# A change to a kernel

A Trainium2 kernel in raw Bass. Each change is traced through the code before it is run; then its result is given, and at the end why.

## The inputs

From the reference program:

~~~python
kernel_name = 'mk_xattn_ffn_d1_seqx_r8_b7a7e5'
~~~

The reference program's inputs, by name, type and shape:

~~~text
x: float32 [4, 256, 256]
ctx_1024: float32 [4, 256, 128]
L0_xattn_in_proj_w: float32 [256, 128]
L0_xattn_conv_w: float32 [256, 1, 4]
L0_xattn_conv_b: float32 [256]
L0_xattn_x_proj_w: float32 [40, 256]
L0_xattn_dt_proj_w: float32 [256, 8]
L0_xattn_dt_proj_b: float32 [256]
L0_xattn_A_log: float32 [256, 16]
L0_xattn_D: float32 [256]
L0_ffn_w1: float32 [1024, 256]
L0_ffn_b1: float32 [1024]
L0_ffn_ln_g: float32 [1024]
L0_ffn_ln_b: float32 [1024]
L0_ffn_w2: float32 [256, 1024]
L0_ffn_b2: float32 [256]
~~~

## The kernel

This version passes the check below. Parts that the changes do not touch are left out, as marked.

~~~python
from contextlib import ExitStack
import concourse.bass as bass
from concourse import mybir
F32 = mybir.dt.float32
BF16 = mybir.dt.bfloat16
I32 = mybir.dt.int32
ACT = mybir.ActivationFunctionType
ALU = mybir.AluOpType
AX = mybir.AxisListType
P = 128
NB, L, D = 4, 256, 256
DM = 128
NS, R, TAPS = 16, 8, 4
HID = 1024
HALVES = D // P
SG = 4
GROUPS = NS // SG
UPB = HALVES * GROUPS
UNITS = NB * UPB
UW = SG * L
RING = 4
TPB = L // P
TILES = NB * TPB
KB = HID // P
HSLOTS = 4
EPS = 1e-5
LEVELS = 127.0
ROUND = 12582912.0
SMALL_E = 2.0 ** -8
C_CONV, C_CB, C_DTB, C_D, C_A = 0, TAPS, TAPS + 1, TAPS + 2, TAPS + 3
CH = C_A + NS
XM = 2 * NS + R
def schedule():
    vec, act, pool, pe = {}, {}, {}, {}
    def put(table, at, *work):
        table.setdefault(at, []).append(work)
    for b in range(1, NB):
        a = UPB * (b - 1)
        put(pe, a, "xdbl", b)
        put(act, a, "copy_xd", b)
        put(pe, a + 1, "dtraw", b)
        put(act, a + 1, "dt_bias", b)
        put(vec, a + 1, "dt_neg", b)
        put(act, a + 2, "dt_exp", b)
        put(pool, a + 2, "dt_series", b)
        put(vec, a + 3, "dt_mask", b)
        put(vec, a + 3, "dt_sum", b)
    for b in (2, 3):
        put(act, b - 1, "copy_xs", b)
        put(vec, b, "conv", b)
    put(act, 4, "silu_u", 2)
    put(act, 4, "silu_u", 3)
    put(act, 5, "weights", 0)
    put(act, 6, "weights", 1)
    put(vec, 6, "weights", 0)
    put(vec, 7, "weights", 1)
    for b in range(NB):
# ... lines 58 to 60 left out
            put(pe, e + 1, "turn_y", 2 * b + h)
            put(vec, e + 2, "x1", 2 * b + h)
        e = UPB * (b + 1)
        put(vec, e + 2, "ln1", b)
        put(pool, e + 2, "root1", b)
        put(vec, e + 3, "quant1", b)
        put(pool, e + 3, "add_b2", b)
        put(pe, e + 3, "turn_q1", b)
        put(act, e + 3, "copy_q1", b)
        for i in range(TPB):
            t = TPB * b + i
            put(pe, e + 4, "mm1", t)
            put(act, e + 5, "silu", t)
            put(vec, e + 6 + i, "bn2", t)
            put(pool, e + 6 + i, "root2a", t)
            put(act, e + 7 + i, "norm", t)
            put(vec, e + 7 + i, "gain", t)
            put(pool, e + 7 + i, "shift", t)
            put(vec, e + 8 + i, "amax2", t)
            put(act, e + 8 + i, "square", t)
            put(pool, e + 9 + i, "root2b", t)
            put(vec, e + 9 + i, "scales2", t)
            put(act, e + 9 + i, "scale2", t)
            put(pool, e + 10 + i, "quant2", t)
            put(pe, e + 10 + i, "turn_q2", t)
            put(act, e + 10 + i, "copy_q2", t)
            put(pe, e + 11 + i, "mm2", t)
            put(vec, e + 12 + i, "res", t)
        for i in range(TPB):
            put(act, e + 5, "gelu", TPB * b + i)
    for works in vec.values():
        works.sort(key=lambda w: w[0] != "gate")
    return vec, act, pool, pe, UNITS + 16
def mixer_ffn(nc, x, ctxT, inwT, xprojT, dtpT, chan, w1T, w2T, rows, ident, spread, out):
    vec_at, act_at, pool_at, pe_at, END = schedule()
    with ExitStack() as ctx:
        def sb(name, shape, dt=F32):
            return ctx.enter_context(nc.sbuf_tensor(name, shape, dt))
        def sem(name):
            return ctx.enter_context(nc.semaphore(name))
        x_nat = sb("x_nat", [P, HALVES, NB, D])
        siluz = sb("siluz", [P, HALVES, NB, L])
        ctx_sb = sb("ctx_sb", [P, NB * L])
# ... lines 104 to 106 left out
        chan_sb = sb("chan_sb", [P, HALVES, CH])
        id_f = sb("id_f", [P, P])
        id_b = sb("id_b", [P, P], BF16)
        ones = sb("ones", [P, P])
        xs = sb("xs", [P, HALVES, L])
        cv = sb("cv", [P, HALVES, NB, L])
        u = cv
        dt = sb("dt", [P, HALVES, NB, L])
# ... lines 115 to 123 left out
        w1q = sb("w1q", [P, HALVES, HID], BF16)
        w2q = sb("w2q", [P, KB, D], BF16)
        rows_sb = sb("rows_sb", [P, 3 * HID + D])
        w_raw = sb("w_raw", [P, 2, 2048])
# ... lines 128 to 135 left out
        res = sb("res", [P, 2, D])
        stats = sb("stats", [P, 8 + 2 + 4, 6])
        zmv = sb("zmv", [P, HALVES * NB, 2])
        zr = sb("zr", [P, 4, HALVES * NB])
# ... lines 140 to 145 left out
        wabs = sb("wabs", [P, 2])
        wmean = sb("wmean", [P, 2, 2])
        m_half = sb("m_half", [P, 8])
        ps = ctx.enter_context(nc.psum_tensor("ps", [P, 8 * 512], F32))
        def bank(n, k=1):
            return ps[:, n * 512:(n + k) * 512]
        yacc = bank(0)[:, 0:L]
        head = bank(1)
        mm2, yT = bank(2)[:, 0:D], bank(2)[:, D:2 * D]
        tq = bank(3).bitcast(BF16)
        mm1 = [bank(4, 2), bank(6, 2)]
        xin = [bank(1), bank(7), bank(4), bank(5)]
        in_ctx, in_inw, in_chan, in_x, in_proj, in_dtp, in_id, in_w1, in_w2, in_rows = (
            sem("in_" + n) for n in ("ctx", "inw", "chan", "x", "proj", "dtp", "id", "w1", "w2", "rows"))
        spread_out = sem("spread_out")
        bc_in = [sem(f"bc_in{g}") for g in range(GROUPS)]
        out_done = [sem("out_done_even"), sem("out_done_odd")]
        consts_set, zeros_set, id_cast = sem("consts_set"), sem("zeros_set"), sem("id_cast")
        z_stats, z_aggr, z_small, z_ready = sem("z_stats"), sem("z_aggr"), sem("z_small"), sem("z_ready")
        expA_done, negA_ready = sem("expA_done"), sem("negA_ready")
        wabs_done, wsum_ready, wmean_step = sem("wabs_done"), sem("wsum_ready"), sem("wmean_step")
        w_scaled, w_clip = sem("w_scaled"), sem("w_clip")
        xin_ready, xs_copied, conv_step, u_ready = sem("xin_ready"), sem("xs_copied"), sem("conv_step"), sem("u_ready")
        xdbl_ready, xd_copied, dtraw_ready = sem("xdbl_ready"), sem("xd_copied"), sem("dtraw_ready")
        dt_v, dt_negd, dt_e, dt_ln = sem("dt_v"), sem("dt_negd"), sem("dt_e"), sem("dt_ln")
        dt_ser, dt_step, dt_cp = sem("dt_ser"), sem("dt_step"), sem("dt_cp")
# ... lines 172 to 184 left out
        def where(k):
            return k // UPB, k // GROUPS % HALVES, k % GROUPS
        block = ctx.enter_context(nc.Block())
        @block.sync
        def _(sp):
            sp.dma_start(ctx_sb[:, :], ctxT).then_inc(in_ctx, 16)
            sp.dma_start(chan_sb[:, :, :], chan).then_inc(in_chan, 16)
            for h in range(HALVES):
                sp.dma_start(x_nat[:, h], x[:, h * P:(h + 1) * P, :].rearrange("b p d -> p b d")).then_inc(in_x, 16)
            sp.dma_start(w_raw[:, 0].rearrange("p (k n) -> p k n", k=HALVES),
                         w1T.rearrange("(k p) n -> p k n", p=P)).then_inc(in_w1, 16)
            sp.dma_start(w_raw[:, 1].rearrange("p (k n) -> p k n", k=KB),
                         w2T.rearrange("(k p) n -> p k n", p=P)).then_inc(in_w2, 16)
            def store(t):
                sp.wait_ge(res_done, t + 1)
                sp.dma_start(out[t // TPB, t % TPB * P:(t % TPB + 1) * P, :], res[:, t % 2, :])\
                    .then_inc(out_done[t % 2], 16)
            for b in range(NB):
                sp.wait_ge(xd_copied, b + 1)
                sp.dma_start(spread[b], xd[0:2 * NS, b, :]).then_inc(spread_out, 16)
                sp.wait_ge(spread_out, 16 * (b + 1))
                for g in range(GROUPS):
                    if b:
                        last = UPB * b - GROUPS + g
                        sp.wait_ge(dbu_done, last + 1)
                        sp.wait_ge(prod_done, last + 1)
                    sp.dma_start(bc[:, g].rearrange("p a s l -> p (a s l)"),
                                 spread[b, 2 * SG * g:2 * SG * (g + 1), :].rearrange("s l -> (s l)").partition_broadcast(P))\
                        .then_inc(bc_in[g], 16)
                if b == 0:
                    sp.dma_start(rows_sb[:, :], rows.partition_broadcast(P)).then_inc(in_rows, 16)
                if b >= 2:
                    for i in range(TPB):
                        store(TPB * (b - 2) + i)
            for t in range(TPB * (NB - 2), TILES):
                store(t)
            for s in out_done:
                sp.wait_ge(s, 16 * TILES // 2)
        @block.tensor
        def _(pe):
            turned, made = [0], [0]
            pe.wait_ge(in_ctx, 16)
            pe.wait_ge(in_inw, 16)
            for b in range(NB):
                for h in range(HALVES):
                    mm = nc.tensor.matmul(xin[b][:, h * L:(h + 1) * L], inw_sb[:, h * P:(h + 1) * P],
                                          ctx_sb[:, b * L:(b + 1) * L], start=True, stop=True)
                mm.then_inc(xin_ready, 1)
            def xdbl(b):
                if b == 0:
                    pe.wait_ge(in_proj, 16)
                    pe.wait_ge(xs_copied, 1)
                else:
                    pe.wait_ge(dt_v, HALVES * b)
                pe.wait_ge(u_ready, b + 1)
                for h in range(HALVES):
                    mm = nc.tensor.matmul(head[0:XM, 0:L], xproj_sb[:, h, :], u[:, h, b, :], start=h == 0, stop=h == 1)
                mm.then_inc(xdbl_ready, 1)
            def dtraw(b):
                if b == 0:
                    pe.wait_ge(in_dtp, 16)
                pe.wait_ge(xd_copied, b + 1)
                for h in range(HALVES):
                    mm = nc.tensor.matmul(head[:, h * L:(h + 1) * L], dtp_sb[2 * NS:XM, h * P:(h + 1) * P],
                                          xd[2 * NS:XM, b, :], start=True, stop=True)
                mm.then_inc(dtraw_ready, 1)
            def sum_states(k):
                b, h, ng = where(k)
                if ng == 0 and k:
                    pe.wait_ge(gate_step, 2 * (k // GROUPS) - 1)
                pe.wait_ge(prod_done, k + 1)
                for i in range(SG):
                    mm = nc.tensor.matmul(yacc, id_f[:, :], st[:, k % RING, i * L:(i + 1) * L],
                                          start=ng == 0 and i == 0, stop=ng == GROUPS - 1 and i == SG - 1)
                mm.then_inc(summed, 1)
            def turn_y(g):
                pe.wait_ge(gate_step, 2 * g + 2)
                if g:
                    pe.wait_ge(x1_half, g)
                if made[0]:
                    pe.wait_ge(res_done, made[0])
                for i in range(TPB):
                    mm = nc.tensor.transpose(yT[:, i * P:(i + 1) * P], yg[:, g % 2, i * P:(i + 1) * P], id_f[:, :])
                mm.then_inc(y_turned, 1)
                turned[0] = g + 1
            def turn_q1(b):
                pe.wait_ge(q1_done, b + 1)
                if b == 0:
# ... lines 273 to 281 left out
            def do_mm1(t):
# ... lines 283 to 285 left out
                if t == 0:
                    pe.wait_ge(in_rows, 16)
                    pe.wait_ge(w_clip, 4)
                    pe.wait_ge(xs_copied, NB)
                if b:
                    pe.wait_ge(silu_done, t - 1)
                for n in range(2):
# ... lines 293 to 296 left out
                mm.then_inc(mm1_done, 1)
            def turn_q2(t):
                pe.wait_ge(q2_done, t + 1)
                pe.wait_ge(q1T_done, made_q1[0])
# ... lines 301 to 313 left out
                mm.then_inc(mm2_done, 1)
                made[0] = t + 1
            made_q1, made_q2 = [0], [0]
            work = {"xdbl": xdbl, "dtraw": dtraw, "turn_y": turn_y, "turn_q1": turn_q1, "mm1": do_mm1,
                    "turn_q2": turn_q2, "mm2": do_mm2}
            xdbl(0)
            dtraw(0)
            pe.wait_ge(in_id, 16)
            pe.wait_ge(wabs_done, 2)
            pe.wait_ge(consts_set, 1)
            nc.tensor.matmul(bank(6)[:, 0:2], ones[:, :], wabs[:, :], start=True, stop=True).then_inc(wsum_ready, 1)
            for k in range(END):
                if 0 <= k - 1 < UNITS:
                    sum_states(k - 1)
# ... lines 328 to 330 left out
        def _(act):
            act.dma_start(inw_sb[:, :], inwT).then_inc(in_inw, 16)
            act.dma_start(xproj_sb[:, :, :], xprojT).then_inc(in_proj, 16)
            act.dma_start(dtp_sb[2 * NS:XM, :], dtpT).then_inc(in_dtp, 16)
            act.dma_start(id_f[:, :], ident).then_inc(in_id, 16)
            def copy_xs(b):
                act.wait_ge(xin_ready, b + 1)
                if b:
                    act.wait_ge(conv_step, 2 * TAPS * b)
                nc.scalar.activation(xs[:, :, :].rearrange("p h l -> p (h l)"), xin[b], ACT.Copy).then_inc(xs_copied, 1)
            def silu_u(b):
                act.wait_ge(conv_step, 2 * TAPS * (b + 1))
                nc.scalar.activation(u[:, :, b, :], cv[:, :, b, :], ACT.Silu).then_inc(u_ready, 1)
            def copy_xd(b):
                act.wait_ge(xdbl_ready, b + 1)
                nc.scalar.activation(xd[:, b, :], head[0:XM, 0:L], ACT.Copy).then_inc(xd_copied, 1)
            def dt_bias(b):
                act.wait_ge(dtraw_ready, b + 1)
                if b:
                    act.wait_ge(dt_step, 3 * b)
                for h in range(HALVES):
                    nc.scalar.activation(sp_v[:, h, :], head[:, h * L:(h + 1) * L], ACT.Identity,
                                         bias=chan_sb[:, h, C_DTB:C_DTB + 1]).then_inc(dt_v, 1)
            def dt_exp(b):
                act.wait_ge(dt_negd, b + 1)
                nc.scalar.activation(sp_e[:, :, :], sp_e[:, :, :], ACT.Exp).then_inc(dt_e, 1)
                act.wait_ge(dt_e, b + 1)
                nc.scalar.activation(sp_ln[:, :, :], sp_e[:, :, :], ACT.Ln, bias=1.0).then_inc(dt_ln, 1)
            def exps(k):
                b, h, ng = where(k)
                if k == 0:
                    act.wait_ge(negA_ready, 1)
                    act.wait_ge(zeros_set, 1)
                act.wait_ge(dt_step, 3 * b + 2)
                if k >= RING:
                    act.wait_ge(scanned, k - RING + 1)
                for i in range(SG):
                    n = SG * ng + i
                    e = nc.scalar.activation(dA[:, k % RING, i * L + 1:(i + 1) * L], dt[:, h, b, 1:L], ACT.Exp,
                                             scale=negA[:, h, n:n + 1])
                e.then_inc(exp_done, 1)
            def scale_weights(i):
                act.wait_ge(wmean_step, 3)
                nc.scalar.activation(w_raw[:, i], w_raw[:, i], ACT.Identity, bias=ROUND,
                                     scale=wmean[:, i, 1:2]).then_inc(w_scaled, 1)
            def copy_q1(b):
                act.wait_ge(q1_turned, b + 1)
                if b:
                    act.wait_ge(mm1_done, TPB * b)
                nc.scalar.activation(q1T[:, :, :, :].rearrange("p t h n -> p (t h n)"), tq[:, 0:TPB * HALVES * P],
                                     ACT.Copy).then_inc(q1T_done, 1)
            def silu(t):
                i = t % TPB
                act.wait_ge(mm1_done, t + 1)
                if t == 0:
                    act.wait_ge(w_clip, 4)
                if t >= HSLOTS:
                    act.wait_ge(q2_done, t - HSLOTS + 1)
                nc.scalar.activation(hid[:, t % HSLOTS], mm1[i], ACT.Silu, scale=sm1[:, 4, i:i + 1]).then_inc(silu_done, 1)
            def gelu(t):
                act.wait_ge(silu_done, t + 1)
                nc.scalar.activation(hid[:, t % HSLOTS], hid[:, t % HSLOTS], ACT.Gelu).then_inc(gelu_done, 1)
            def norm(t):
                act.wait_ge(root2a_step, 3 * t + 3)
                nc.scalar.activation(hid[:, t % HSLOTS], hid[:, t % HSLOTS], ACT.Identity, bias=sm2[:, t % 2, 2:3],
                                     scale=sm2[:, t % 2, 1:2]).then_inc(norm_done, 1)
            def square(t):
                act.wait_ge(shifted, t + 1)
                if t:
                    act.wait_ge(sq_done, t)
                if t >= 2:
                    act.wait_ge(root2b_step, 2 * (t - 2) + 1)
                nc.scalar.activation(junk[:, :], hid[:, t % HSLOTS], ACT.Square,
                                     accum_out=sm2[:, t % 2, 3:4]).then_inc(sq_done, 1)
            def scale2(t):
                act.wait_ge(sc2_step, 6 * t + 3)
                act.wait_ge(amax2_done, t + 1)
                nc.scalar.activation(hid[:, t % HSLOTS], hid[:, t % HSLOTS], ACT.Identity, bias=ROUND,
                                     scale=sm2[:, t % 2, 8:9]).then_inc(w_done, 1)
            def copy_q2(t):
                act.wait_ge(q2_turned, t + 1)
                if t >= 2:
                    act.wait_ge(mm2_done, t - 1)
                nc.scalar.activation(q2T[:, t % 2].rearrange("p k n -> p (k n)"), tq, ACT.Copy).then_inc(q2T_done, 1)
            work = {"copy_xs": copy_xs, "silu_u": silu_u, "copy_xd": copy_xd, "dt_bias": dt_bias, "dt_exp": dt_exp,
                    "weights": scale_weights, "copy_q1": copy_q1, "silu": silu, "gelu": gelu, "norm": norm,
                    "square": square, "scale2": scale2, "copy_q2": copy_q2}
            def silu_z(b):
                act.wait_ge(z_small, 4)
                for h in range(HALVES):
                    j = h * NB + b
                    nc.scalar.activation(siluz[:, h, b, :], x_nat[:, h, b, :], ACT.Silu,
                                         bias=zr[:, 3, j:j + 1], scale=zr[:, 1, j:j + 1]).then_inc(z_ready, 1)
            copy_xs(0)
            silu_u(0)
            copy_xs(1)
            copy_xd(0)
            silu_u(1)
            dt_bias(0)
            silu_z(0)
            silu_z(1)
            silu_z(2)
            silu_z(3)
            nc.scalar.preload_act_table_set("natural_log_exp_and_others")
            act.wait_ge(in_chan, 16)
            nc.scalar.activation(negA[:, :, :], chan_sb[:, :, C_A:CH], ACT.Exp).then_inc(expA_done, 1)
            dt_exp(0)
            exps(0)
            exps(1)
            exps(2)
            for i, s in enumerate((in_w1, in_w2)):
                act.wait_ge(s, 16)
                nc.scalar.activation((w1q if i == 0 else w2q)[:, :, :].rearrange("p k n -> p (k n)"), w_raw[:, i],
                                     ACT.Abs, accum_out=wabs[:, i:i + 1]).then_inc(wabs_done, 1)
            for k in range(END):
                if k + 3 < UNITS:
                    exps(k + 3)
# ... lines 448 to 450 left out
        def _(pool):
            ts, tt = nc.gpsimd.tensor_scalar, nc.gpsimd.tensor_tensor
            nc.gpsimd.memset(ones[:, :], 1.0)
            nc.gpsimd.memset(dA[:, :, :].rearrange("p r (s l) -> p (r s) l", l=L)[:, :, 0:1], 0.0).then_inc(zeros_set, 1)
            nc.gpsimd.memset(m_half[:, :], -0.5).then_inc(consts_set, 1)
            pool.wait_ge(z_aggr, HALVES * NB)
            pool.wait_ge(consts_set, 1)
            ts(zr[:, 0, :], zmv[:, :, 1], EPS, None, ALU.add).then_inc(z_small, 1)
            pool.wait_ge(z_small, 1)
            tt(zr[:, 1, :], zr[:, 0, :], m_half[:, :], ALU.pow).then_inc(z_small, 1)
            pool.wait_ge(z_small, 2)
            tt(zr[:, 2, :], zr[:, 1, :], zmv[:, :, 0], ALU.mult).then_inc(z_small, 1)
            pool.wait_ge(z_small, 3)
            ts(zr[:, 3, :], zr[:, 2, :], -1.0, None, ALU.mult).then_inc(z_small, 1)
            pool.wait_ge(expA_done, 1)
            ts(negA[:, :, :], negA[:, :, :], -1.0, None, ALU.mult).then_inc(negA_ready, 1)
            def dt_series(b):
                pool.wait_ge(dt_e, b + 1)
                if b:
                    pool.wait_ge(dt_step, 3 * b)
                ts(sp_ser[:, :, :], sp_e[:, :, :], -0.5, 1.0, ALU.mult, ALU.add).then_inc(dt_ser, 1)
                pool.wait_ge(dt_ser, 2 * b + 1)
                tt(sp_ser[:, :, :], sp_ser[:, :, :], sp_e[:, :, :], ALU.mult).then_inc(dt_ser, 1)
            def prod(k):
                b, h, ng = where(k)
                pool.wait_ge(bc_in[ng], 16 * (b + 1))
                pool.wait_ge(scanned, k + 1)
                s = st[:, k % RING, :]
                tt(s, s, bc[:, ng, 1].rearrange("p s l -> p (s l)"), ALU.mult).then_inc(prod_done, 1)
            def root1(b):
                pool.wait_ge(mv1_done, TPB * (b + 1))
                if b:
                    pool.wait_ge(sc1_step, 6 * b)
                ts(sm1[:, 0, :], mv1[:, :, 1], 1.0 + EPS, EPS * EPS, ALU.mult, ALU.add).then_inc(root1_step, 1)
                pool.wait_ge(root1_step, 2 * b + 1)
                tt(sm1[:, 1, :], sm1[:, 0, :], m_half[:, 0:TPB], ALU.pow).then_inc(root1_step, 1)
            def add_b2(b):
                pool.wait_ge(xc_done, TPB * (b + 1))
                if b == 0:
                    pool.wait_ge(in_rows, 16)
                tt(x_nat[:, :, b, :], x_nat[:, :, b, :],
                   rows_sb[:, 3 * HID:3 * HID + D].unsqueeze(1).to_broadcast([P, TPB, D]), ALU.add).then_inc(b2_added, 1)
            def root2a(t):
                s = sm2[:, t % 2, :]
                pool.wait_ge(mv2_done, t + 1)
                if t >= 2:
                    pool.wait_ge(norm_done, t - 1)
                ts(s[:, 0:1], mv2[:, t % 2, 1:2], EPS, None, ALU.add).then_inc(root2a_step, 1)
                pool.wait_ge(root2a_step, 3 * t + 1)
                tt(s[:, 1:2], s[:, 0:1], m_half[:, 0:1], ALU.pow).then_inc(root2a_step, 1)
                pool.wait_ge(root2a_step, 3 * t + 2)
                ts(s[:, 2:3], mv2[:, t % 2, 0:1], s[:, 1:2], -1.0, ALU.mult, ALU.mult).then_inc(root2a_step, 1)
            def shift(t):
                h = hid[:, t % HSLOTS]
                pool.wait_ge(gained, t + 1)
                tt(h, h, rows_sb[:, 2 * HID:3 * HID], ALU.add).then_inc(shifted, 1)
            def root2b(t):
                s = sm2[:, t % 2, :]
                pool.wait_ge(sq_done, t + 1)
                if t >= 2:
                    pool.wait_ge(sc2_step, 6 * (t - 1))
                ts(s[:, 4:5], s[:, 3:4], 1.0 / HID, EPS, ALU.mult, ALU.add).then_inc(root2b_step, 1)
                pool.wait_ge(root2b_step, 2 * t + 1)
                tt(s[:, 5:6], s[:, 4:5], m_half[:, 0:1], ALU.pow).then_inc(root2b_step, 1)
            def quant2(t):
                pool.wait_ge(w_done, t + 1)
                if t >= 2:
                    pool.wait_ge(q2_turned, t - 1)
                ts(q2[:, t % 2, :], hid[:, t % HSLOTS], 1.0, -ROUND, ALU.mult, ALU.add).then_inc(q2_done, 1)
            work = {"dt_series": dt_series, "root1": root1, "add_b2": add_b2, "root2a": root2a, "shift": shift,
                    "root2b": root2b, "quant2": quant2}
            dt_series(0)
            for k in range(END):
# ... lines 524 to 528 left out
        def _(dve):
            ts, tt, stt = nc.vector.tensor_scalar, nc.vector.tensor_tensor, nc.vector.scalar_tensor_tensor
            def conv(b):
                n = 2 * TAPS * b
                dve.wait_ge(xs_copied, b + 1)
                for s in range(TAPS):
                    for h in range(HALVES):
                        w = chan_sb[:, h, C_CONV + TAPS - 1 - s:C_CONV + TAPS - s]
                        o = cv[:, h, b, :]
                        if s == 0:
                            ins = ts(o, xs[:, h, :], w, chan_sb[:, h, C_CB:C_CB + 1], ALU.mult, ALU.add)
                        else:
                            dve.wait_ge(conv_step, n + 2 * (s - 1) + h + 1)
                            ins = stt(out=o[:, s:L], in0=xs[:, h, 0:L - s], scalar=w, in1=o[:, s:L],
                                      op0=ALU.mult, op1=ALU.add)
                        ins.then_inc(conv_step, 1)
            def dt_neg(b):
                dve.wait_ge(dt_v, HALVES * (b + 1))
                if b:
                    dve.wait_ge(dt_step, 3 * b)
                stt(out=sp_e[:, :, :], in0=sp_v[:, :, :], scalar=-1.0, in1=sp_v[:, :, :], op0=ALU.mult,
                    op1=ALU.min).then_inc(dt_negd, 1)
            def dt_mask(b):
                dve.wait_ge(dt_e, b + 1)
                ts(sp_mask[:, :, :], sp_e[:, :, :], SMALL_E, None, ALU.is_lt).then_inc(dt_step, 1)
            def dt_sum(b):
                dve.wait_ge(dt_step, 3 * b + 1)
                dve.wait_ge(dt_ln, b + 1)
                dve.wait_ge(dt_ser, 2 * b + 2)
                flat = "p h l -> p (h l)"
                nc.vector.copy_predicated(sp_ln[:, :, :].rearrange(flat), sp_mask[:, :, :].rearrange(flat).bitcast(I32),
                                          sp_ser[:, :, :].rearrange(flat)).then_inc(dt_cp, 1)
                dve.wait_ge(dt_cp, b + 1)
                stt(out=dt[:, :, b, :], in0=sp_v[:, :, :], scalar=0.0, in1=sp_ln[:, :, :], op0=ALU.max,
                    op1=ALU.add).then_inc(dt_step, 1)
                dve.wait_ge(dt_step, 3 * b + 2)
                tt(dtu[:, :, b, :], dt[:, :, b, :], u[:, :, b, :], ALU.mult).then_inc(dt_step, 1)
            def mult(k):
                b, h, ng = where(k)
                dve.wait_ge(bc_in[ng], 16 * (b + 1))
                if ng == 0 and h == 0:
                    dve.wait_ge(dt_step, 3 * b + 3)
                if k >= RING:
                    dve.wait_ge(scanned, k - RING + 1)
                tt(dBu[:, k % RING, :].rearrange("p (s l) -> p s l", s=SG),
                   dtu[:, h, b, :].unsqueeze(1).to_broadcast([P, SG, L]), bc[:, ng, 0], ALU.mult).then_inc(dbu_done, 1)
            def scan(k):
                dve.wait_ge(dbu_done, k + 1)
                dve.wait_ge(exp_done, k + 1)
                if k >= RING:
                    dve.wait_ge(summed, k - RING + 1)
                nc.vector.tensor_tensor_scan(st[:, k % RING, :], dA[:, k % RING, :], dBu[:, k % RING, :], 0.0,
                                             ALU.mult, ALU.add).then_inc(scanned, 1)
            def clip_weights(i):
                n = 2 * i
                q = (w1q if i == 0 else w2q)[:, :, :].rearrange("p k n -> p (k n)")
                dve.wait_ge(w_scaled, i + 1)
                ts(w_raw[:, i], w_raw[:, i], ROUND, -1.0, ALU.subtract, ALU.max).then_inc(w_clip, 1)
                dve.wait_ge(w_clip, n + 1)
                ts(q, w_raw[:, i], 1.0, None, ALU.min).then_inc(w_clip, 1)
# ... lines 589 to 599 left out
            def add_x1(g):
                b, h = g // 2, g % 2
                dve.wait_ge(y_turned, g + 1)
                tt(x_nat[:, :, b, h * P:(h + 1) * P], x_nat[:, :, b, h * P:(h + 1) * P],
                   yT.rearrange("p (t d) -> p t d", t=TPB), ALU.add).then_inc(x1_half, 1)
# ... lines 605 to 655 left out
            def gain(t):
                h = hid[:, t % HSLOTS]
                dve.wait_ge(norm_done, t + 1)
                tt(h, h, rows_sb[:, HID:2 * HID], ALU.mult).then_inc(gained, 1)
            def do_amax2(t):
                dve.wait_ge(shifted, t + 1)
                if t >= 2:
                    dve.wait_ge(sc2_step, 6 * (t - 1))
                nc.vector.tensor_reduce(am2[:, t % 2:t % 2 + 1], hid[:, t % HSLOTS], AX.X, ALU.max,
                                        apply_absolute_value=True).then_inc(amax2_done, 1)
            def scales2(t):
                n, s = 6 * t, [sm2[:, t % 2, j:j + 1] for j in range(12)]
                dve.wait_ge(amax2_done, t + 1)
                if t >= 2:
                    dve.wait_ge(w_done, t - 1)
                    dve.wait_ge(res_done, t - 1)
                ts(s[6], am2[:, t % 2:t % 2 + 1], 1.0 / LEVELS, None, ALU.mult).then_inc(sc2_step, 1)
                dve.wait_ge(sc2_step, n + 1)
                nc.vector.reciprocal(s[7], s[6]).then_inc(sc2_step, 1)
                dve.wait_ge(sc2_step, n + 2)
                dve.wait_ge(root2b_step, 2 * t + 2)
                stt(out=s[8], in0=s[5], scalar=LEVELS / EPS, in1=s[7], op0=ALU.mult, op1=ALU.min).then_inc(sc2_step, 1)
                tt(s[9], s[6], s[5], ALU.mult).then_inc(sc2_step, 1)
                dve.wait_ge(sc2_step, n + 4)
                ts(s[10], s[9], EPS / LEVELS, wmean[:, 1, 0:1], ALU.max, ALU.mult).then_inc(sc2_step, 1)
                dve.wait_ge(sc2_step, n + 5)
                dve.sem_inc(sc2_step, 1)
            def result(t):
# ... lines 684 to 687 left out
                    dve.wait_ge(out_done[t % 2], 16 * (t // 2))
                stt(out=res[:, t % 2, :], in0=mm2, scalar=sm2[:, t % 2, 10:11], in1=x_nat[:, i, b, :],
                    op0=ALU.mult, op1=ALU.add).then_inc(res_done, 1)
            dve.wait_ge(in_chan, 16)
            conv(0)
            conv(1)
            dve.wait_ge(in_x, 16 * HALVES)
            for j in range(HALVES * NB):
                nc.vector.bn_stats(stats[:, j, :], x_nat[:, j // NB, j % NB, :]).then_inc(z_stats, 1)
            for j in range(HALVES * NB):
                dve.wait_ge(z_stats, j + 1)
                nc.vector.bn_aggr(zmv[:, j, :], stats[:, j, :]).then_inc(z_aggr, 1)
            dt_neg(0)
            dve.wait_ge(in_id, 16)
            nc.vector.tensor_copy(id_b[:, :], id_f[:, :]).then_inc(id_cast, 1)
            dt_mask(0)
            dt_sum(0)
            mult(0)
            work = {"conv": conv, "dt_neg": dt_neg, "dt_mask": dt_mask, "dt_sum": dt_sum, "weights": clip_weights,
                    "gate": gate, "x1": add_x1, "ln1": ln1, "quant1": quant1, "bn2": bn2, "gain": gain,
                    "amax2": do_amax2, "scales2": scales2, "res": result}
            for k in range(END):
                if k + 1 < UNITS:
                    mult(k + 1)
                if k < UNITS:
                    scan(k)
                if k == 1:
                    dve.wait_ge(wsum_ready, 1)
                    for i in range(2):
                        ts(wmean[:, i, 0:1], bank(6)[:, i:i + 1], 1.0 / (HID * D), EPS, ALU.mult, ALU.max)\
                            .then_inc(wmean_step, 1)
                    dve.wait_ge(wmean_step, 2)
                    nc.vector.reciprocal(wmean[:, :, 1], wmean[:, :, 0]).then_inc(wmean_step, 1)
                for name, i in vec_at.get(k, []):
                    work[name](i)
def kernel(x, ctx_1024, L0_xattn_in_proj_w, L0_xattn_conv_w, L0_xattn_conv_b, L0_xattn_x_proj_w,
           L0_xattn_dt_proj_w, L0_xattn_dt_proj_b, L0_xattn_A_log, L0_xattn_D, L0_ffn_w1, L0_ffn_b1,
           L0_ffn_ln_g, L0_ffn_ln_b, L0_ffn_w2, L0_ffn_b2):
    import numpy as np
    import concourse.bacc as bacc
    from concourse.bass_utils import run_bass_kernel_spmd
    def halves(a):
        return np.ascontiguousarray(a.reshape(HALVES, P, -1).transpose(1, 0, 2))
    f = np.asarray
    xp = f(L0_xattn_x_proj_w)
    bcw = xp[R:].reshape(2, GROUPS, SG, D).transpose(1, 0, 2, 3).reshape(2 * NS, D)
    chan = np.concatenate([f(L0_xattn_conv_w)[:, 0, :], f(L0_xattn_conv_b)[:, None], f(L0_xattn_dt_proj_b)[:, None],
                           f(L0_xattn_D)[:, None], f(L0_xattn_A_log)], axis=1)
    data = {
        "x": np.ascontiguousarray(f(x)),
        "ctxT": np.ascontiguousarray(f(ctx_1024).reshape(NB * L, DM).T),
        "inwT": np.ascontiguousarray(f(L0_xattn_in_proj_w).T),
        "xprojT": halves(np.concatenate([bcw, xp[:R]], axis=0).T),
        "dtpT": np.ascontiguousarray(f(L0_xattn_dt_proj_w).T),
        "chan": halves(chan),
        "w1T": np.ascontiguousarray(f(L0_ffn_w1).T),
        "w2T": np.ascontiguousarray(f(L0_ffn_w2).T),
        "rows": np.concatenate([f(L0_ffn_b1), f(L0_ffn_ln_g), f(L0_ffn_ln_b), f(L0_ffn_b2)]),
        "ident": np.eye(P, dtype=np.float32),
    }
    nc = bacc.Bacc("TRN2", target_bir_lowering=False, num_devices=1)
    args = [nc.dram_tensor(n, a.shape, mybir.dt.from_np(a.dtype), kind="ExternalInput").ap() for n, a in data.items()]
    spread = nc.dram_tensor("spread", (NB, 2 * NS, L), F32, kind="Internal").ap()
    out = nc.dram_tensor("out", (NB, L, D), F32, kind="ExternalOutput").ap()
    mixer_ffn(nc, *args, spread, out)
    r = run_bass_kernel_spmd(nc, [data], core_ids=[0])
    return r.results[0]["out"]
~~~

## The check

Each version is built for the chip and then run in the instruction-level simulator with its race detector on. The run must end, and the outputs must be finite and agree with the reference within bounds. A version can fail by a data race, a semaphore race, a deadlock, NaN or inf, wrong values, a read of memory that it has not written, or a refusal by the build. The simulator fills memory that was never written with NaN and refuses most reads of bytes that still belong to an earlier tile. The race detector takes semaphore waits and drains, with what follows from them, as order. Queue order serves between TensorE's matmuls and transposes, except in the row-tile case below; on another engine it does not order a compute instruction's write after an earlier compute instruction's read, whatever the distance. It also counts as data races, when nothing orders them, two engines on one PSUM bank and 32-partition quadrant, reads included; two matmuls from different row tiles of one tiling mode into one bank and quadrant; and two Pool instructions in which different Q7 cores both read or both write the same 16 partitions, the cores being counted from each operand's start partition. A wait on an engine's compute instruction covers its earlier compute instructions. Most reads of SBUF or PSUM bytes last written under another tensor's name are refused, padding included.

## Change 1, to the kernel above

~~~diff
--- before.py
+++ after.py
@@ -30,26 +30,39 @@
 C_CONV, C_CB, C_DTB, C_D, C_A = 0, TAPS, TAPS + 1, TAPS + 2, TAPS + 3
 CH = C_A + NS
 XM = 2 * NS + R
+LAG = {"ln1": 2, "root1": 2, "quant1": 3, "turn_q1": 3, "add_b2": 4, "copy_q1": 4, "mm1": 5, "silu": 6, "gelu": 6,
+       "bn2": 8, "root2a": 8, "norm": 9, "gain": 10, "shift": 10, "amax2": 11, "square": 11, "root2b": 11,
+       "scales2": 12, "scale2": 13, "quant2": 13, "turn_q2": 13, "copy_q2": 14, "mm2": 14, "res": 15}
+DTLAG = {"xdbl": 0, "copy_xd": 1, "dtraw": 1, "dt_bias": 2, "dt_neg": 3, "dt_exp": 3, "dt_series": 3, "dt_mask": 4,
+         "dt_sum": 4}
+SPLIT = {"gain", "shift", "amax2", "square", "root2b", "scales2", "scale2", "quant2", "turn_q2", "copy_q2", "mm2", "res"}
+VECTOR = ("dt_neg", "dt_mask", "dt_sum", "ln1", "quant1", "bn2", "gain", "amax2", "scales2", "res")
+SCALAR = ("copy_xd", "dt_bias", "dt_exp", "copy_q1", "silu", "gelu", "norm", "square", "scale2", "copy_q2")
+POOL = ("dt_series", "root1", "add_b2", "root2a", "shift", "root2b", "quant2")
+PER_TILE = ("mm1", "silu", "gelu", "bn2", "root2a", "norm", "gain", "shift", "amax2", "square", "root2b", "scales2",
+            "scale2", "quant2", "turn_q2", "copy_q2", "mm2", "res")
 def schedule():
     vec, act, pool, pe = {}, {}, {}, {}
     def put(table, at, *work):
         table.setdefault(at, []).append(work)
+    def place(step, at, i):
+        table = vec if step in VECTOR else act if step in SCALAR else pool if step in POOL else pe
+        put(table, at, step, i)
     for b in range(1, NB):
-        a = UPB * (b - 1)
-        put(pe, a, "xdbl", b)
-        put(act, a, "copy_xd", b)
-        put(pe, a + 1, "dtraw", b)
-        put(act, a + 1, "dt_bias", b)
-        put(vec, a + 1, "dt_neg", b)
-        put(act, a + 2, "dt_exp", b)
-        put(pool, a + 2, "dt_series", b)
-        put(vec, a + 3, "dt_mask", b)
-        put(vec, a + 3, "dt_sum", b)
-    for b in (2, 3):
-        put(act, b - 1, "copy_xs", b)
-        put(vec, b, "conv", b)
+        for step, lag in DTLAG.items():
+            place(step, UPB * (b - 1) + lag, b)
+    put(vec, 0, "z_norm", 0)
+    put(pool, 0, "z_root", 0)
+    put(vec, 1, "conv", 2)
+    put(vec, 2, "conv", 3)
+    put(act, 1, "sum_weights", 0)
+    put(act, 1, "sum_weights", 1)
+    put(pe, 2, "wsum", 0)
+    put(vec, 3, "wmean", 0)
     put(act, 4, "silu_u", 2)
     put(act, 4, "silu_u", 3)
+    for b in range(NB):
+        put(act, 4, "silu_z", b)
     put(act, 5, "weights", 0)
     put(act, 6, "weights", 1)
     put(vec, 6, "weights", 0)
@@ -61,36 +74,17 @@
             put(pe, e + 1, "turn_y", 2 * b + h)
             put(vec, e + 2, "x1", 2 * b + h)
         e = UPB * (b + 1)
-        put(vec, e + 2, "ln1", b)
-        put(pool, e + 2, "root1", b)
-        put(vec, e + 3, "quant1", b)
-        put(pool, e + 3, "add_b2", b)
-        put(pe, e + 3, "turn_q1", b)
-        put(act, e + 3, "copy_q1", b)
-        for i in range(TPB):
-            t = TPB * b + i
-            put(pe, e + 4, "mm1", t)
-            put(act, e + 5, "silu", t)
-            put(vec, e + 6 + i, "bn2", t)
-            put(pool, e + 6 + i, "root2a", t)
-            put(act, e + 7 + i, "norm", t)
-            put(vec, e + 7 + i, "gain", t)
-            put(pool, e + 7 + i, "shift", t)
-            put(vec, e + 8 + i, "amax2", t)
-            put(act, e + 8 + i, "square", t)
-            put(pool, e + 9 + i, "root2b", t)
-            put(vec, e + 9 + i, "scales2", t)
-            put(act, e + 9 + i, "scale2", t)
-            put(pool, e + 10 + i, "quant2", t)
-            put(pe, e + 10 + i, "turn_q2", t)
-            put(act, e + 10 + i, "copy_q2", t)
-            put(pe, e + 11 + i, "mm2", t)
-            put(vec, e + 12 + i, "res", t)
-        for i in range(TPB):
-            put(act, e + 5, "gelu", TPB * b + i)
-    for works in vec.values():
-        works.sort(key=lambda w: w[0] != "gate")
-    return vec, act, pool, pe, UNITS + 16
+        for step, lag in LAG.items():
+            if step in PER_TILE:
+                for i in range(TPB):
+                    place(step, e + lag + i * (step in SPLIT), TPB * b + i)
+            else:
+                place(step, e + lag, b)
+    order = {"gate": -3, "turn_y": -2, "x1": -1}
+    for table in (vec, pe):
+        for works in table.values():
+            works.sort(key=lambda w: order.get(w[0], 0))
+    return vec, act, pool, pe, UNITS + max(LAG.values()) + 2
 def mixer_ffn(nc, x, ctxT, inwT, xprojT, dtpT, chan, w1T, w2T, rows, ident, spread, out):
     vec_at, act_at, pool_at, pe_at, END = schedule()
     with ExitStack() as ctx:
@@ -108,7 +102,6 @@
         id_f = sb("id_f", [P, P])
         id_b = sb("id_b", [P, P], BF16)
         ones = sb("ones", [P, P])
-        xs = sb("xs", [P, HALVES, L])
         cv = sb("cv", [P, HALVES, NB, L])
         u = cv
         dt = sb("dt", [P, HALVES, NB, L])
@@ -155,8 +148,8 @@
         tq = bank(3).bitcast(BF16)
         mm1 = [bank(4, 2), bank(6, 2)]
         xin = [bank(1), bank(7), bank(4), bank(5)]
-        in_ctx, in_inw, in_chan, in_x, in_proj, in_dtp, in_id, in_w1, in_w2, in_rows = (
-            sem("in_" + n) for n in ("ctx", "inw", "chan", "x", "proj", "dtp", "id", "w1", "w2", "rows"))
+        in_ctx0, in_ctx, in_inw, in_chan, in_x, in_proj, in_dtp, in_id, in_w1, in_w2, in_rows = (
+            sem("in_" + n) for n in ("ctx0", "ctx", "inw", "chan", "x", "proj", "dtp", "id", "w1", "w2", "rows"))
         spread_out = sem("spread_out")
         bc_in = [sem(f"bc_in{g}") for g in range(GROUPS)]
         out_done = [sem("out_done_even"), sem("out_done_odd")]
@@ -165,7 +158,7 @@
         expA_done, negA_ready = sem("expA_done"), sem("negA_ready")
         wabs_done, wsum_ready, wmean_step = sem("wabs_done"), sem("wsum_ready"), sem("wmean_step")
         w_scaled, w_clip = sem("w_scaled"), sem("w_clip")
-        xin_ready, xs_copied, conv_step, u_ready = sem("xin_ready"), sem("xs_copied"), sem("conv_step"), sem("u_ready")
+        xin_ready, conv_step, u_ready = sem("xin_ready"), sem("conv_step"), sem("u_ready")
         xdbl_ready, xd_copied, dtraw_ready = sem("xdbl_ready"), sem("xd_copied"), sem("dtraw_ready")
         dt_v, dt_negd, dt_e, dt_ln = sem("dt_v"), sem("dt_negd"), sem("dt_e"), sem("dt_ln")
         dt_ser, dt_step, dt_cp = sem("dt_ser"), sem("dt_step"), sem("dt_cp")
@@ -187,8 +180,9 @@
         block = ctx.enter_context(nc.Block())
         @block.sync
         def _(sp):
-            sp.dma_start(ctx_sb[:, :], ctxT).then_inc(in_ctx, 16)
+            sp.dma_start(ctx_sb[:, 0:L], ctxT[:, 0:L]).then_inc(in_ctx0, 16)
             sp.dma_start(chan_sb[:, :, :], chan).then_inc(in_chan, 16)
+            sp.dma_start(ctx_sb[:, L:NB * L], ctxT[:, L:NB * L]).then_inc(in_ctx, 16)
             for h in range(HALVES):
                 sp.dma_start(x_nat[:, h], x[:, h * P:(h + 1) * P, :].rearrange("b p d -> p b d")).then_inc(in_x, 16)
             sp.dma_start(w_raw[:, 0].rearrange("p (k n) -> p k n", k=HALVES),
@@ -223,17 +217,18 @@
         @block.tensor
         def _(pe):
             turned, made = [0], [0]
-            pe.wait_ge(in_ctx, 16)
             pe.wait_ge(in_inw, 16)
-            for b in range(NB):
+            def xproject(b):
+                pe.wait_ge(*((in_ctx, 16) if b else (in_ctx0, 16)))
                 for h in range(HALVES):
                     mm = nc.tensor.matmul(xin[b][:, h * L:(h + 1) * L], inw_sb[:, h * P:(h + 1) * P],
                                           ctx_sb[:, b * L:(b + 1) * L], start=True, stop=True)
                 mm.then_inc(xin_ready, 1)
+            xproject(0)
+            xproject(1)
             def xdbl(b):
                 if b == 0:
                     pe.wait_ge(in_proj, 16)
-                    pe.wait_ge(xs_copied, 1)
                 else:
                     pe.wait_ge(dt_v, HALVES * b)
                 pe.wait_ge(u_ready, b + 1)
@@ -257,6 +252,10 @@
                     mm = nc.tensor.matmul(yacc, id_f[:, :], st[:, k % RING, i * L:(i + 1) * L],
                                           start=ng == 0 and i == 0, stop=ng == GROUPS - 1 and i == SG - 1)
                 mm.then_inc(summed, 1)
+            def wsum(_):
+                pe.wait_ge(wabs_done, 2)
+                pe.wait_ge(consts_set, 1)
+                nc.tensor.matmul(bank(6)[:, 0:2], ones[:, :], wabs[:, :], start=True, stop=True).then_inc(wsum_ready, 1)
             def turn_y(g):
                 pe.wait_ge(gate_step, 2 * g + 2)
                 if g:
@@ -286,7 +285,7 @@
                 if t == 0:
                     pe.wait_ge(in_rows, 16)
                     pe.wait_ge(w_clip, 4)
-                    pe.wait_ge(xs_copied, NB)
+                    pe.wait_ge(conv_step, 2 * TAPS * NB)
                 if b:
                     pe.wait_ge(silu_done, t - 1)
                 for n in range(2):
@@ -314,14 +313,13 @@
                 mm.then_inc(mm2_done, 1)
                 made[0] = t + 1
             made_q1, made_q2 = [0], [0]
-            work = {"xdbl": xdbl, "dtraw": dtraw, "turn_y": turn_y, "turn_q1": turn_q1, "mm1": do_mm1,
+            work = {"wsum": wsum, "xdbl": xdbl, "dtraw": dtraw, "turn_y": turn_y, "turn_q1": turn_q1, "mm1": do_mm1,
                     "turn_q2": turn_q2, "mm2": do_mm2}
             xdbl(0)
             dtraw(0)
+            xproject(2)
+            xproject(3)
             pe.wait_ge(in_id, 16)
-            pe.wait_ge(wabs_done, 2)
-            pe.wait_ge(consts_set, 1)
-            nc.tensor.matmul(bank(6)[:, 0:2], ones[:, :], wabs[:, :], start=True, stop=True).then_inc(wsum_ready, 1)
             for k in range(END):
                 if 0 <= k - 1 < UNITS:
                     sum_states(k - 1)
@@ -333,11 +331,6 @@
             act.dma_start(xproj_sb[:, :, :], xprojT).then_inc(in_proj, 16)
             act.dma_start(dtp_sb[2 * NS:XM, :], dtpT).then_inc(in_dtp, 16)
             act.dma_start(id_f[:, :], ident).then_inc(in_id, 16)
-            def copy_xs(b):
-                act.wait_ge(xin_ready, b + 1)
-                if b:
-                    act.wait_ge(conv_step, 2 * TAPS * b)
-                nc.scalar.activation(xs[:, :, :].rearrange("p h l -> p (h l)"), xin[b], ACT.Copy).then_inc(xs_copied, 1)
             def silu_u(b):
                 act.wait_ge(conv_step, 2 * TAPS * (b + 1))
                 nc.scalar.activation(u[:, :, b, :], cv[:, :, b, :], ACT.Silu).then_inc(u_ready, 1)
@@ -412,36 +405,30 @@
                 if t >= 2:
                     act.wait_ge(mm2_done, t - 1)
                 nc.scalar.activation(q2T[:, t % 2].rearrange("p k n -> p (k n)"), tq, ACT.Copy).then_inc(q2T_done, 1)
-            work = {"copy_xs": copy_xs, "silu_u": silu_u, "copy_xd": copy_xd, "dt_bias": dt_bias, "dt_exp": dt_exp,
-                    "weights": scale_weights, "copy_q1": copy_q1, "silu": silu, "gelu": gelu, "norm": norm,
-                    "square": square, "scale2": scale2, "copy_q2": copy_q2}
+            def sum_weights(i):
+                act.wait_ge((in_w1, in_w2)[i], 16)
+                nc.scalar.activation((w1q, w2q)[i][:, :, :].rearrange("p k n -> p (k n)"), w_raw[:, i],
+                                     ACT.Abs, accum_out=wabs[:, i:i + 1]).then_inc(wabs_done, 1)
             def silu_z(b):
                 act.wait_ge(z_small, 4)
                 for h in range(HALVES):
                     j = h * NB + b
                     nc.scalar.activation(siluz[:, h, b, :], x_nat[:, h, b, :], ACT.Silu,
                                          bias=zr[:, 3, j:j + 1], scale=zr[:, 1, j:j + 1]).then_inc(z_ready, 1)
-            copy_xs(0)
+            work = {"silu_u": silu_u, "silu_z": silu_z, "sum_weights": sum_weights, "copy_xd": copy_xd, "dt_bias": dt_bias, "dt_exp": dt_exp,
+                    "weights": scale_weights, "copy_q1": copy_q1, "silu": silu, "gelu": gelu, "norm": norm,
+                    "square": square, "scale2": scale2, "copy_q2": copy_q2}
             silu_u(0)
-            copy_xs(1)
             copy_xd(0)
             silu_u(1)
-            dt_bias(0)
-            silu_z(0)
-            silu_z(1)
-            silu_z(2)
-            silu_z(3)
             nc.scalar.preload_act_table_set("natural_log_exp_and_others")
             act.wait_ge(in_chan, 16)
             nc.scalar.activation(negA[:, :, :], chan_sb[:, :, C_A:CH], ACT.Exp).then_inc(expA_done, 1)
+            dt_bias(0)
             dt_exp(0)
             exps(0)
             exps(1)
             exps(2)
-            for i, s in enumerate((in_w1, in_w2)):
-                act.wait_ge(s, 16)
-                nc.scalar.activation((w1q if i == 0 else w2q)[:, :, :].rearrange("p k n -> p (k n)"), w_raw[:, i],
-                                     ACT.Abs, accum_out=wabs[:, i:i + 1]).then_inc(wabs_done, 1)
             for k in range(END):
                 if k + 3 < UNITS:
                     exps(k + 3)
@@ -453,17 +440,18 @@
             nc.gpsimd.memset(ones[:, :], 1.0)
             nc.gpsimd.memset(dA[:, :, :].rearrange("p r (s l) -> p (r s) l", l=L)[:, :, 0:1], 0.0).then_inc(zeros_set, 1)
             nc.gpsimd.memset(m_half[:, :], -0.5).then_inc(consts_set, 1)
-            pool.wait_ge(z_aggr, HALVES * NB)
-            pool.wait_ge(consts_set, 1)
-            ts(zr[:, 0, :], zmv[:, :, 1], EPS, None, ALU.add).then_inc(z_small, 1)
-            pool.wait_ge(z_small, 1)
-            tt(zr[:, 1, :], zr[:, 0, :], m_half[:, :], ALU.pow).then_inc(z_small, 1)
-            pool.wait_ge(z_small, 2)
-            tt(zr[:, 2, :], zr[:, 1, :], zmv[:, :, 0], ALU.mult).then_inc(z_small, 1)
-            pool.wait_ge(z_small, 3)
-            ts(zr[:, 3, :], zr[:, 2, :], -1.0, None, ALU.mult).then_inc(z_small, 1)
             pool.wait_ge(expA_done, 1)
             ts(negA[:, :, :], negA[:, :, :], -1.0, None, ALU.mult).then_inc(negA_ready, 1)
+            def z_root(_):
+                pool.wait_ge(z_aggr, HALVES * NB)
+                pool.wait_ge(consts_set, 1)
+                ts(zr[:, 0, :], zmv[:, :, 1], EPS, None, ALU.add).then_inc(z_small, 1)
+                pool.wait_ge(z_small, 1)
+                tt(zr[:, 1, :], zr[:, 0, :], m_half[:, :], ALU.pow).then_inc(z_small, 1)
+                pool.wait_ge(z_small, 2)
+                tt(zr[:, 2, :], zr[:, 1, :], zmv[:, :, 0], ALU.mult).then_inc(z_small, 1)
+                pool.wait_ge(z_small, 3)
+                ts(zr[:, 3, :], zr[:, 2, :], -1.0, None, ALU.mult).then_inc(z_small, 1)
             def dt_series(b):
                 pool.wait_ge(dt_e, b + 1)
                 if b:
@@ -517,7 +505,7 @@
                 if t >= 2:
                     pool.wait_ge(q2_turned, t - 1)
                 ts(q2[:, t % 2, :], hid[:, t % HSLOTS], 1.0, -ROUND, ALU.mult, ALU.add).then_inc(q2_done, 1)
-            work = {"dt_series": dt_series, "root1": root1, "add_b2": add_b2, "root2a": root2a, "shift": shift,
+            work = {"z_root": z_root, "dt_series": dt_series, "root1": root1, "add_b2": add_b2, "root2a": root2a, "shift": shift,
                     "root2b": root2b, "quant2": quant2}
             dt_series(0)
             for k in range(END):
@@ -530,16 +518,16 @@
             ts, tt, stt = nc.vector.tensor_scalar, nc.vector.tensor_tensor, nc.vector.scalar_tensor_tensor
             def conv(b):
                 n = 2 * TAPS * b
-                dve.wait_ge(xs_copied, b + 1)
+                dve.wait_ge(xin_ready, b + 1)
                 for s in range(TAPS):
                     for h in range(HALVES):
                         w = chan_sb[:, h, C_CONV + TAPS - 1 - s:C_CONV + TAPS - s]
                         o = cv[:, h, b, :]
                         if s == 0:
-                            ins = ts(o, xs[:, h, :], w, chan_sb[:, h, C_CB:C_CB + 1], ALU.mult, ALU.add)
+                            ins = ts(o, xin[b][:, h * L:(h + 1) * L], w, chan_sb[:, h, C_CB:C_CB + 1], ALU.mult, ALU.add)
                         else:
                             dve.wait_ge(conv_step, n + 2 * (s - 1) + h + 1)
-                            ins = stt(out=o[:, s:L], in0=xs[:, h, 0:L - s], scalar=w, in1=o[:, s:L],
+                            ins = stt(out=o[:, s:L], in0=xin[b][:, h * L:(h + 1) * L - s], scalar=w, in1=o[:, s:L],
                                       op0=ALU.mult, op1=ALU.add)
                         ins.then_inc(conv_step, 1)
             def dt_neg(b):
@@ -688,22 +676,30 @@
                     dve.wait_ge(out_done[t % 2], 16 * (t // 2))
                 stt(out=res[:, t % 2, :], in0=mm2, scalar=sm2[:, t % 2, 10:11], in1=x_nat[:, i, b, :],
                     op0=ALU.mult, op1=ALU.add).then_inc(res_done, 1)
+            def z_norm(_):
+                dve.wait_ge(in_x, 16 * HALVES)
+                for j in range(HALVES * NB):
+                    nc.vector.bn_stats(stats[:, j, :], x_nat[:, j // NB, j % NB, :]).then_inc(z_stats, 1)
+                for j in range(HALVES * NB):
+                    dve.wait_ge(z_stats, j + 1)
+                    nc.vector.bn_aggr(zmv[:, j, :], stats[:, j, :]).then_inc(z_aggr, 1)
+            def mean_weights(_):
+                dve.wait_ge(wsum_ready, 1)
+                for i in range(2):
+                    ts(wmean[:, i, 0:1], bank(6)[:, i:i + 1], 1.0 / (HID * D), EPS, ALU.mult, ALU.max)\
+                        .then_inc(wmean_step, 1)
+                dve.wait_ge(wmean_step, 2)
+                nc.vector.reciprocal(wmean[:, :, 1], wmean[:, :, 0]).then_inc(wmean_step, 1)
             dve.wait_ge(in_chan, 16)
             conv(0)
             conv(1)
-            dve.wait_ge(in_x, 16 * HALVES)
-            for j in range(HALVES * NB):
-                nc.vector.bn_stats(stats[:, j, :], x_nat[:, j // NB, j % NB, :]).then_inc(z_stats, 1)
-            for j in range(HALVES * NB):
-                dve.wait_ge(z_stats, j + 1)
-                nc.vector.bn_aggr(zmv[:, j, :], stats[:, j, :]).then_inc(z_aggr, 1)
             dt_neg(0)
             dve.wait_ge(in_id, 16)
             nc.vector.tensor_copy(id_b[:, :], id_f[:, :]).then_inc(id_cast, 1)
             dt_mask(0)
             dt_sum(0)
             mult(0)
-            work = {"conv": conv, "dt_neg": dt_neg, "dt_mask": dt_mask, "dt_sum": dt_sum, "weights": clip_weights,
+            work = {"z_norm": z_norm, "wmean": mean_weights, "conv": conv, "dt_neg": dt_neg, "dt_mask": dt_mask, "dt_sum": dt_sum, "weights": clip_weights,
                     "gate": gate, "x1": add_x1, "ln1": ln1, "quant1": quant1, "bn2": bn2, "gain": gain,
                     "amax2": do_amax2, "scales2": scales2, "res": result}
             for k in range(END):
@@ -711,13 +707,6 @@
                     mult(k + 1)
                 if k < UNITS:
                     scan(k)
-                if k == 1:
-                    dve.wait_ge(wsum_ready, 1)
-                    for i in range(2):
-                        ts(wmean[:, i, 0:1], bank(6)[:, i:i + 1], 1.0 / (HID * D), EPS, ALU.mult, ALU.max)\
-                            .then_inc(wmean_step, 1)
-                    dve.wait_ge(wmean_step, 2)
-                    nc.vector.reciprocal(wmean[:, :, 1], wmean[:, :, 0]).then_inc(wmean_step, 1)
                 for name, i in vec_at.get(k, []):
                     work[name](i)
 def kernel(x, ctx_1024, L0_xattn_in_proj_w, L0_xattn_conv_w, L0_xattn_conv_b, L0_xattn_x_proj_w,
~~~

### Trace

**1. Hunks, in order.**
- - `LAG`, `DTLAG`, `SPLIT`, `place`: the slots of the dt and FFN steps are re-derived. `res` goes from `e + 12 + i` to `e + 15 + i`, `mm2` from `e + 11 + i` to `e + 14 + i`, `bn2` from `e + 6 + i` to `e + 8`. `z_norm`, `z_root`, `sum_weights`, `wsum`, `wmean`, `silu_z` move into slots. Vector and TensorE works are sorted.
- `xs`, `copy_xs`, `xs_copied` go; conv reads PSUM `xin[b]` (banks 1, 7, 4, 5).
- `in_ctx0` is new; `ctx_sb` is loaded in two DMAs.
- TensorE: `xproject(0)`, `(1)`, then `xdbl(0)`, `dtraw(0)`, then `xproject(2)`, `(3)`; `wsum` (bank 6) becomes a work; `do_mm1` waits `conv_step`.
- ScalarE: `dt_bias(0)` moves after `negA`; `silu_z` moves to slot 4, `sum_weights` to slot 1.
- Pool: the z root becomes a work.
- VectorE: the conv operands, `z_norm` and `mean_weights` become works.
- The SP store section is not altered.

**2. The split ctx load.** `xproject(0)` reads `ctx_sb[:, 0:256]` and waits `in_ctx0` 16. `xproject(1)` reads columns 256:512 and waits `in_ctx` 16, as do 2 and 3. Each semaphore has one DMA, so 16 means all of it landed. Closed.

**3. Is PSUM legal as conv input?** `stt(... in0=xin[b][...], in1=o[:, s:L])` has one PSUM tensor and one SBUF tensor. The Trainium skill's PSUM page allows VectorE at most one tensor input from PSUM and does not count pointer scalars, so `w` adds nothing. For s=3, h=1 the source is columns 256:509, 253 wide, matching `o[:, 3:256]`. Legal.

**4. Does TensorE overwrite or collide with a bank that conv still reads?** Bank 1: `xdbl(0)` waits `u_ready` 1, which `silu_u(0)` gives after `conv_step` 8, the last step of conv(0). Bank 7 belongs to conv(1); `wsum` writes only bank 6. Banks 4 and 5: conv(2) and conv(3) wait `xin_ready` 3 and 4. Before mm1 touches banks 4 to 7, `do_mm1` waits `conv_step` 32 at t=0, which covers all four convs. The mean's bank 6 reads precede `w_clip` 4 through `wmean_step` and `w_scaled`. Closed by those waits.

**5. Does the prologue still start?** VectorE runs conv(0), conv(1), `dt_neg(0)`. ScalarE runs `silu_u(0)`, `copy_xd(0)`, `silu_u(1)` (`conv_step` 16), `negA`, `dt_bias(0)`. `dt_neg(0)` waits `dt_v` 2, and `dt_bias(0)` waits `dtraw_ready`; TensorE reaches `dtraw(0)` after `xd_copied` 1. Pool waits `expA_done`, then runs `dt_series(0)` on `dt_e` 1. No cycle.

**6. Early works.** Slot 0: `z_norm` on VectorE feeds `z_root` on Pool through `z_aggr` 8. `silu_z` in ScalarE slot 4 waits `z_small` 4. `sum_weights` in slot 1 feeds `wsum` in TensorE slot 2, then `wmean` in VectorE slot 3; `weights` 0 in ScalarE slot 5 waits `wmean_step` 3. No backward edge appears.

`silu_z` reads `x_nat` later than it did, and `add_x1` writes it. That order depends on the `z_ready` wait in `gate`, whose lines are left out; no verdict is drawn from it.

**7. FFN chain within one batch.** With e=8 for b=0: mm1 at 13, silu and gelu at 14, bn2 and root2a at 16, norm at 17, gain and shift at 18/19, amax2, square and root2b at 19/20, scales2 at 20/21, scale2, quant2 and turn_q2 at 21/22, copy_q2 and mm2 at 22/23, res at 23/24. Each stage's printed waits name a stage in the same or an earlier slot. `silu(4)` waits `q2_done` 1, from `quant2(0)` in slot 21, and sits in slot 30. Ring reuse on the engines closes.

**8. Is anything outside the engine slots tied to when `res` runs?** SP is one in-order program:

`if b >= 2:` ... `store(TPB * (b - 2) + i)`, with `sp.wait_ge(res_done, t + 1)`.

At b=2, after the four bc DMAs of batch 2, SP waits `res_done` 1 for store(0), then `res_done` 2 for store(1). Only then does b=3 begin: `xd_copied` 4, the spread DMA, and the bc DMAs that raise `bc_in[g]` to 64.

Consumer side: VectorE's slot k runs `mult(k + 1)`, then `scan(k)`, then the works of `vec_at`. In slot 23 that is `mult(24)`. `where(24)` = (24 // 8, 24 // 4 % 2, 24 % 4) = (3, 0, 0), so `mult(24)` waits `bc_in[0]` at 16*(3+1) = 64. Batches 0, 1 and 2 give only 48.

Producer side: `res` has lag 15 and is in `SPLIT`, so tile 0 is in slot 8+15+0 = 23 and tile 1 in slot 24. `res(0)` is a work of slot 23, issued after `mult(24)` on the same queue; `res(1)` is behind it too.

The cycle: `mult(24)` waits for `bc_in[0]` 64; SP must pass store(0) and store(1) to issue that DMA; store(0) waits `res_done` 1; `res(0)` stands behind `mult(24)` on VectorE. `result` is partly left out, but its `then_inc(res_done, 1)` is printed and is the only increment seen.

**9. Does the old schedule show the same count?** There `res(0)` was in slot 20 and `res(1)` in slot 21, both ahead of `mult(24)` in slot 23, so SP passed the stores in time. The lag of 15 moves them to 23 and 24. Sorting does not rescue it: `order` acts only within a slot's works, and `mult` is called before that loop.

**10. Could an earlier batch hang first?** `mult(16)` in slot 15 needs batch 2's bc DMAs. At b=1 SP has no store, and the b=2 DMAs precede the stores. So units up to 23 run, and the stop comes in slot 23.

**11. Forecast.** The hang in step 8 needs no timing: it follows from program order on SP and VectorE on every schedule. The `x_nat` order in step 6 is only possible and rests on unseen lines. The expected result is a deadlock, with VectorE at `mult(24)` and SP at store(0).

Verdict before the run: it deadlocks (chance of passing: 3 in 100).

### Result

The version deadlocked.

~~~text
DeadlockException: Deadlock detected!
simulate(): machine quiescent with 42 timeline(s) still parked — deadlock:
  core 0 I-1203: parked on SemWait { wait: SyncWait { sync_type: semaphore, id: 147, ant_name: Some("scanned"), wait_mode: sem_ge_imm, wait_value: Some(24), wait_reg: None }, receive_overhead_ns: 35 }
  core 0 I-1807: parked on SemWait { wait: SyncWait { sync_type: semaphore, id: 112, ant_name: Some("bc_in0"), wait_mode: sem_ge_imm, wait_value: Some(64), wait_reg: None }, receive_overhead_ns: 11 }
  core 0 I-400: parked on SemWait { wait: SyncWait { sync_type: semaphore, id: 183, ant_name: Some("res_done"), wait_mode: sem_ge_imm, wait_value: Some(1), wait_reg: None }, receive_overhead_ns: 29 }
  core 0 I-929: parked on SemWait { wait: SyncWait { sync_type: semaphore, id: 147, ant_name: Some("scanned"), wa
~~~

## Trying a fix

Step 8 found it: the message's `bc_in0` 64 is `mult(24)`, and its `res_done` 1 is the count that `store(0)` waits for. The `scanned` 24 wait needs `scan(23)`, queued behind `mult(24)`. The last line is cut. The stores must follow batch 3's broadcasts, which keeps the new lags.

~~~diff
--- before.py
+++ after.py
@@ -208,8 +208,5 @@
                 if b == 0:
                     sp.dma_start(rows_sb[:, :], rows.partition_broadcast(P)).then_inc(in_rows, 16)
-                if b >= 2:
-                    for i in range(TPB):
-                        store(TPB * (b - 2) + i)
-            for t in range(TPB * (NB - 2), TILES):
+            for t in range(TILES):
                 store(t)
             for s in out_done:
~~~

Batch 3's first broadcast then waits only for `xd_copied` 4, `spread_out` 64 and units up to 20, all before `mult(24)`. Its last broadcast needs `prod_done` 24, and `mult(27)` comes after `scan(23)`. Each tile is still stored once, in order; `res(2)` in slot 31 comes after the broadcasts, so its reuse wait can be met. The risk left is a hidden fault in unprinted waits, such as those of `gate`. Chance of passing: 86 in 100.

The patched version passed the check.

The run confirms that the cycle is gone and that no second fault shows; the patched version was not run on a chip. The patch cures the fault and keeps all of change 1. It gives up only the place of store(0) and store(1) ahead of batch 3's DMAs. "must follow batch 3's broadcasts" is too strong: stores on another queue, or earlier slots for `res` together with the steps that it waits for, could also break the cycle. A shorter lag for `res` alone need not do: at 14 `res(1)` still stands behind `mult(24)`, and at 12 `res(0)` in slot 20 would wait for `mm2(0)` in slot 22, which stands behind `sum_states(21)` and so needs `scan(21)` from slot 21.

## Why change 1 failed

The rule comes from the code: a wait blocks everything behind it on its queue, so a queue that feeds loads may not first wait for work queued behind the consumer of those loads. Before the change, `res` at `e + 12 + i` kept both stores satisfiable before batch 3. A chip would hang as well (not run), as the same semaphore waits can never be met.

The trace in hindsight. The forecast was right, by the true cause. Step 8 decided it, and step 9's old slots 20 and 21 and step 10's finding that the b=2 DMAs precede the stores both recount correctly. One clause is inexact: step 10 says that units up to 23 run, but `scan(23)` follows `mult(24)` on VectorE, so unit 23 gets its `mult` and not its scan. Step 7 gives mm2 at 22/23 and res at 23/24, which the lags 14 and 15 confirm.

Step 6 left the `x_nat` order between `silu_z` and `add_x1` to unseen lines of `gate`; the patched version keeps that code, and its pass shows no race there. Step 8 relied on the one printed increment of `res_done`, and the message agrees with it.

To carry over. When work is moved to later slots of a software schedule, check every other in-order queue that waits on its semaphore, here SP's stores among them, and see whether loads needed by an earlier-issued instruction stand behind that wait.
